# A change to a kernel

A Trainium2 kernel in Tile for eight cores. Each change is traced through the code before it is run; then its result is given, and at the end why.

## The inputs

From the reference program:

~~~python
kernel_name = 'mk_audio_tower_d1_tok_aud1d512_r4_2ed2b3'
~~~

The reference program's inputs, by name, type and shape, before any split over the cores:

~~~text
x: bfloat16 [64, 5000]
L0_tok_weight: bfloat16 [16, 5000, 128]
L0_tok_bias: bfloat16 [16, 128]
L0_tok_mask: bfloat16 [5000, 128]
L0_attn_W_dq: bfloat16 [128, 64]
L0_attn_W_uq: bfloat16 [64, 128]
L0_attn_W_qr: bfloat16 [64, 16]
L0_attn_W_dkv: bfloat16 [128, 85]
L0_attn_W_ukv: bfloat16 [85, 256]
L0_attn_W_kr: bfloat16 [128, 16]
L0_attn_W_o: bfloat16 [128, 128]
L0_attn_q_ln_g: bfloat16 [64]
L0_attn_q_ln_b: bfloat16 [64]
L0_attn_kv_ln_g: bfloat16 [85]
L0_attn_kv_ln_b: bfloat16 [85]
L0_ffn_gate_w: bfloat16 [64, 128]
L0_ffn_w1: bfloat16 [64, 128, 64]
L0_ffn_w3: bfloat16 [64, 128, 64]
L0_ffn_w2: bfloat16 [64, 64, 128]
L0_ffn_sw1: bfloat16 [128, 128]
L0_ffn_sw3: bfloat16 [128, 128]
L0_ffn_sw2: bfloat16 [128, 128]
~~~

## The kernel

This version passes the check below.

~~~python
import contextlib
import ml_dtypes
import numpy as np
from concourse import mybir, bass
A = ("core_a", "core_b", "hbm")
BF = mybir.dt.bfloat16
F32 = mybir.dt.float32
I32 = mybir.dt.int32
OP = mybir.AluOpType
ACT = mybir.ActivationFunctionType
AX = mybir.AxisListType
NEG = -1e30
SC = 1.0 / np.sqrt(18.0)
def input_shard_spec():
    return {
        "x": (None, A),
        "L0_tok_weight": (None, A, None),
        "L0_tok_mask": (A, None),
        "L0_ffn_w1": (A, None, None),
        "L0_ffn_w3": (A, None, None),
        "L0_ffn_w2": (A, None, None),
    }
def _tables():
    t = np.arange(128)
    pos = t % 16
    q = t[:, None] % 32
    k = np.arange(32)[None, :]
    allowed = (q // 16 == k // 16) & (k <= q)
    mb = np.where(allowed, 0.0, NEG).astype(np.float32)
    tok = t.reshape(16, 2, 4).transpose(1, 0, 2).reshape(-1)
    ut = (tok[:, None] < tok[None, :]).astype(np.float32)
    bt = np.concatenate([mb, mb, ut], 1)
    qt = np.ones((128, 128), np.float32)
    for p in range(128):
        c = p % 32
        if c in (16, 17):
            qt[p] = np.cos(pos)
        elif c in (18, 19):
            qt[p] = np.sin(pos)
    ft = np.concatenate([qt, np.cos(pos)[:, None], np.sin(pos)[:, None]], 1)
    place = np.zeros((32, 384), np.float32)
    for h in range(8):
        for c in range(2):
            place[2 * h + c, 32 * h + 16 + c] = 1.0
            place[16 + 2 * h + c, 32 * h + 18 + c] = 1.0
    low = np.zeros((8, 8 * 128), np.float32)
    for r in range(8):
        low[:r, r * 128:(r + 1) * 128] = 1.0
    b = ml_dtypes.bfloat16
    return bt.astype(b), ft.astype(np.float32), place.astype(b), low.astype(b)
def kernel(tc, ins, outs):
    nc = tc.nc
    out = outs[0]
    W = ins["L0_tok_weight"]
    bt_np, ft_np, place_np, low_np = _tables()
    bt_d = nc.inline_tensor(bt_np)
    ft_d = nc.inline_tensor(ft_np)
    place_d = nc.inline_tensor(place_np)
    low_d = nc.inline_tensor(low_np)
    pid = nc.sync.partition_id()
    ET = mybir.EngineType
    CH = [2, 3, 3, 2, 2, 1, 1, 1, 1]
    with tc.sbuf_pool(name="sb", bufs=1) as sb, \
         tc.psum_pool(name="psh", bufs=1) as psh, \
         tc.psum_pool(name="psm", bufs=2) as psm, \
         contextlib.ExitStack() as psd_open, \
         tc.manual_schedule(engines={ET.PE, ET.Activation, ET.DVE, ET.SP, ET.Pool}):
        psd = psd_open.enter_context(tc.psum_pool(name="psd", bufs=1))
        def T(shape, dt, name):
            return sb.tile(shape, dt, name=name)
        def misc(dt=F32):
            t = psm.tile([128, 512], F32, name="m")
            return t[:] if dt == F32 else t[:].bitcast(BF)
        dummy = psd.tile([128, 512], F32, name="dummy")
        h_ps = psh.tile([128, 512], F32, name="h")
        h = h_ps[:, 0:128]
        def halves(ap):
            return ap.rearrange("p (a k b) -> p k a b", k=2, b=4)
        zt = T([128, 128], BF, "zt")
        nc.vector.memset(zt[:], 0.0)
        def warm(n, cols=128):
            r = zt[:] if cols == 128 else zt[:].unsqueeze(1).broadcast_to([128, cols // 128, 128])
            for _ in range(n):
                nc.tensor.matmul(dummy[:, 0:cols], lhsT=zt[:], rhs=r, start=True, stop=True, skip_group_check=True)
        ident = T([128, 128], BF, "ident")
        nc.gpsimd.memset(ident[:], 1.0)
        nc.gpsimd.affine_select(ident[:], ident[:], pattern=[[-1, 128]], compare_op=OP.is_equal,
                                fill=0.0, base=0, channel_multiplier=1)
        ident = ident[:]
        xs = T([64, 625], BF, "xs")
        mk = T([125, 640], BF, "mk")
        nc.scalar.preload_act_table_set("abs_reciprocal_sqrt_and_small")
        wt = []
        e0 = 0
        for c, n in enumerate(CH):
            w = T([125, n, 640], BF, "w%d" % c)
            src = W[e0:e0 + n].rearrange("e (p j) d -> p e (j d)", p=125)
            nc.sync.dma_start(out=w[:], in_=src)
            wt.append(w)
            e0 += n
            if c == 0:
                nc.sync.dma_start(out=mk[:], in_=ins["L0_tok_mask"].rearrange("(p j) d -> p (j d)", p=125))
                nc.sync.dma_start(out=xs[:], in_=ins["x"][:, :])
        wraw = T([128, 213], BF, "wraw")
        kr = T([128, 16], BF, "kr")
        ukv = T([85, 256], BF, "ukv")
        uq = T([64, 128], BF, "uq")
        qr = T([64, 16], BF, "qr")
        wo = T([128, 128], BF, "wo")
        gw = T([64, 128], BF, "gw")
        bias = T([128, 128], BF, "bias")
        gbq = T([64, 2], BF, "gbq")
        gbk = T([117, 2], BF, "gbk")
        sw1 = T([128, 128], BF, "sw1")
        sw3 = T([128, 128], BF, "sw3")
        sw2 = T([128, 128], BF, "sw2")
        bt = T([128, 192], BF, "bt")
        ft = T([128, 130], F32, "ft")
        inv = T([128, 2], F32, "inv")
        wkr = T([117, 384], BF, "wkr")
        low = T([128, 128], BF, "low")
        call = T([128, 128], BF, "call")
        slm = T([128, 128], BF, "slm")
        sgs = T([128, 128], BF, "sgs")
        shift = T([128, 128], BF, "shift")
        zq = T([128, 65], BF, "zq")
        zk = T([128, 118], BF, "zk")
        vv = T([128, 8, 17], BF, "vv")
        GT = T([128, 128], BF, "GT")
        ones = T([128, 128], BF, "ones")
        eps = T([128, 1], F32, "eps")
        wqr = T([64, 8, 32], BF, "wqr")
        aq = T([64, 65], BF, "aq")
        ak = T([117, 118], BF, "ak")
        gbf = T([117, 4], F32, "gbf")
        pq = nc.gpsimd
        pq.memset(bias[:], 0.0)
        pq.dma_start(out=bias[0:16, :], in_=ins["L0_tok_bias"][:, :])
        pq.memset(gbk[:, 0:1], 1.0)
        pq.memset(gbk[:, 1:2], 0.0)
        pq.memset(shift[:], 1.0)
        pq.affine_select(shift[:], shift[:], pattern=[[-1, 128]], compare_op=OP.is_equal,
                         fill=0.0, base=1, channel_multiplier=1)
        pq.memset(zq[:, 0:1], 1.0)
        pq.memset(zk[:, 0:1], 1.0)
        pq.memset(vv[:, :, 16:17], 1.0)
        pq.memset(GT[:], 0.0)
        pq.memset(ones[:], 1.0)
        pq.memset(low[:], 0.0)
        pq.memset(call[:], 0.0)
        pq.memset(slm[:], 0.0)
        pq.memset(sgs[:], 0.0)
        pq.memset(eps[:], 1e-5)
        pq.memset(inv[:, 0:1], 1.0 / 64)
        pq.memset(inv[:, 1:2], 1.0 / 85)
        pq.memset(wqr[:], 0.0)
        pq.memset(wkr[0:85, :], 0.0)
        bias8 = T([128, 128], BF, "bias8")
        pq.tensor_scalar(bias8[:], bias[:], 0.125, None, op0=OP.mult)
        pq.dma_start(out=gbq[:, 0:1], in_=ins["L0_attn_q_ln_g"].rearrange("(p o) -> p o", o=1))
        pq.dma_start(out=gbq[:, 1:2], in_=ins["L0_attn_q_ln_b"].rearrange("(p o) -> p o", o=1))
        pq.dma_start(out=gbk[0:85, 0:1], in_=ins["L0_attn_kv_ln_g"].rearrange("(p o) -> p o", o=1))
        pq.dma_start(out=gbk[0:85, 1:2], in_=ins["L0_attn_kv_ln_b"].rearrange("(p o) -> p o", o=1))
        pq.dma_start(out=kr[:], in_=ins["L0_attn_W_kr"][:, :])
        pq.dma_start(out=qr[:], in_=ins["L0_attn_W_qr"][:, :])
        pq.dma_start(out=wkr[85:117, :], in_=place_d[:, :])
        pq.dma_start(out=wo[:], in_=ins["L0_attn_W_o"][:, :])
        dq = nc.sync
        dq.dma_start(out=wraw[:, 0:64], in_=ins["L0_attn_W_dq"][:, :])
        dq.dma_start(out=wraw[:, 64:149], in_=ins["L0_attn_W_dkv"][:, :])
        dq.dma_start(out=ukv[:], in_=ins["L0_attn_W_ukv"][:, :])
        dq.dma_start(out=uq[:], in_=ins["L0_attn_W_uq"][:, :])
        w1s = T([128, 8, 64], BF, "w1s")
        w3s = T([128, 8, 64], BF, "w3s")
        w2s = T([128, 2, 256], BF, "w2s")
        dq.dma_start(out=gw[:], in_=ins["L0_ffn_gate_w"][:, :])
        dq.dma_start(out=bt[:], in_=bt_d[:, :])
        dq.dma_start(out=w1s[:], in_=ins["L0_ffn_w1"].rearrange("e d h -> d e h"))
        dq.dma_start(out=ft[:], in_=ft_d[:, :])
        dq.dma_start(out=low[0:8, :], in_=low_d[:, bass.ds(pid * 128, 128)])
        mb2 = bt[:, 0:64]
        ut = bt[:, 64:192]
        qtab = ft[:, 0:128]
        cent = T([128, 129], BF, "cent")
        nc.vector.tensor_scalar(cent[:, 0:128], ident, -1.0 / 128, None, op0=OP.add)
        nc.vector.memset(cent[:, 128:129], 1.0 / 128)
        warm(5, 512)
        xT = T([125, 5, 64], BF, "xT")
        xtp = misc(BF)
        for j in range(5):
            nc.tensor.transpose(xtp[0:125, 64 * j:64 * j + 64], xs[:, j:j + 621:5], ident[0:64, 0:64])
        nc.scalar.copy(xT[:].rearrange("p a b -> p (a b)"), xtp[0:125, 0:320])
        mine = T([128, 64, 16], BF, "mine")
        esel = T([128, 64, 32], BF, "esel")
        krp = kr[:].rearrange("p (h c) -> p h c", c=2)
        def pairs(lo):
            return wraw[:, lo:lo + 16].rearrange("p (h c) -> p h c", c=2)
        e0 = 0
        with tc.psum_pool(name="psw", bufs=4) as psw:
            for c, n in enumerate(CH):
                nc.vector.tensor_tensor(wt[c][:], wt[c][:], mk[:].unsqueeze(1).broadcast_to([125, n, 640]), op=OP.mult)
                acc = psw.tile([128, 512], F32, name="acc")
                for i in range(n):
                    nc.tensor.matmul(acc[:, 64 * i:64 * i + 64], lhsT=bias8[:], rhs=ident[:, e0 + i:e0 + i + 1].broadcast_to([128, 64]),
                                     start=True, stop=False, skip_group_check=True)
                    for j in range(5):
                        nc.tensor.matmul(acc[:, 64 * i:64 * i + 64], lhsT=wt[c][:, i, 128 * j:128 * j + 128], rhs=xT[:, j, :],
                                         start=False, stop=(j == 4), skip_group_check=True)
                warm(2 * n if c < len(CH) - 2 else 0)
                nc.scalar.copy(mine[:, :, e0:e0 + n], acc[:, 0:64 * n].rearrange("p (e b) -> p b e", e=n))
                e0 += n
                if c == 1:
                    nc.scalar.mul(esel[:, 0:32, :], ident[:, 0:32].unsqueeze(2).broadcast_to([128, 32, 32]), 2.5)
                if c == 3:
                    nc.scalar.mul(esel[:, 32:64, :], ident[:, 32:64].unsqueeze(2).broadcast_to([128, 32, 32]), 2.5)
        every = T([128, 8, 128], BF, "every")
        w1 = T([128, 8, 512], BF, "w1")
        w3 = T([128, 8, 512], BF, "w3")
        w2 = T([128, 8, 512], BF, "w2")
        fin = [T([128, 512], BF, "fin%d" % k) for k in range(2)]
        cc_open = contextlib.ExitStack()
        cc = cc_open.enter_context(tc.collective(
            replica_groups=[list(range(8))], sems=5,
            shared_outs=[every[:], w1[:], w3[:], w2[:], call[0:8, 0:64], fin[0][:], fin[1][:]]))
        inc = cc.remote_dma_broadcast_einops(every[:], mine[:].rearrange("p b e -> p (b e)"), remote_sem=cc.sems[0],
                                             rearrange="R p (S f) -> S p R f")
        nc.gpsimd.tensor_copy(w3s[0:1, 0, 0:1], mine[0:1, 0, 15:16])
        for e in range(0, 8, 2):
            nc.sync.dma_start(out=w3s[:, e:e + 2, :], in_=ins["L0_ffn_w3"][e:e + 2].rearrange("e d h -> d e h"))
        for g in range(2):
            nc.sync.dma_start(out=w2s[:, g, :], in_=ins["L0_ffn_w2"][4 * g:4 * g + 4].rearrange("e (h j) d -> (e h) (j d)", j=2))
        for k, t in ((1, sw1), (3, sw3)):
            nc.sync.dma_start(out=t[:], in_=ins["L0_ffn_sw%d" % k][:, :])
        for k in range(2):
            nc.sync.dma_start(out=sw2[:, 64 * k:64 * k + 64], in_=ins["L0_ffn_sw2"][:, 64 * k:64 * k + 64])
        cc.wait_inc(cc.sems[0], inc, acquire=[every[:]])
        for k, src, dst in ((1, w1s, w1), (1, w3s, w3), (2, w2s, w2)):
            inc = cc.remote_dma_broadcast_einops(dst[:], src[:].rearrange("p a b -> p (a b)"), remote_sem=cc.sems[k],
                                                 repeat="R p f -> S p R f")
        cc.wait_inc(cc.sems[1], 2 * inc, acquire=[w1[:], w3[:]])
        nc.vector.tensor_copy(wraw[:, 149:165], kr[:])
        nc.vector.tensor_copy(pairs(165)[:, :, 0:1], krp[:, :, 1:2])
        nc.vector.tensor_scalar(pairs(165)[:, :, 1:2], krp[:, :, 0:1], -1.0, None, op0=OP.mult)
        nc.vector.tensor_scalar(pairs(181)[:, :, 0:1], krp[:, :, 1:2], -1.0, None, op0=OP.mult)
        nc.vector.tensor_copy(pairs(181)[:, :, 1:2], krp[:, :, 0:1])
        nc.vector.tensor_copy(wraw[:, 197:213], kr[:])
        nc.vector.tensor_copy(wkr[0:85, 0:256].rearrange("p (h c) -> p h c", c=32)[:, :, 0:16],
                       ukv[:, 0:128].rearrange("p (h c) -> p h c", c=16))
        nc.vector.tensor_copy(wkr[0:85, 256:384], ukv[:, 128:256])
        nc.vector.tensor_copy(wqr[:, :, 0:16], uq[:].rearrange("p (h c) -> p h c", c=16))
        qr3 = qr[:].rearrange("p (h c) -> p h c", c=2)
        nc.vector.tensor_copy(wqr[:, :, 16:18], qr3)
        nc.vector.tensor_copy(wqr[:, :, 18:20], qr3)
        wpp = misc()
        nc.tensor.matmul(wpp[:, 0:213], lhsT=cent[:, 0:128], rhs=wraw[:], start=True, stop=True)
        warm(13)
        nc.scalar.copy(gbf[:, 2:4], gbk[:])
        nc.scalar.mul(gbf[0:64, 0:1], gbq[:, 0:1], float(8.0 * SC))
        nc.scalar.activation(ak[:], shift[0:117, 0:118], ACT.Copy, scale=gbf[:, 2:3])
        nc.scalar.copy(ak[:, 0:1], gbk[:, 1:2])
        nc.scalar.activation(aq[:], shift[0:64, 0:65], ACT.Copy, scale=gbf[0:64, 0:1])
        nc.scalar.mul(aq[:, 0:1], gbq[:, 1:2], float(SC))
        wp = T([128, 213], BF, "wp")
        rs = T([128, 2], F32, "rs")
        nc.vector.reduce_sum(rs[:, 0:1], wpp[:, 0:64], axis=AX.X)
        nc.vector.reduce_sum(rs[:, 1:2], wpp[:, 64:149], axis=AX.X)
        nc.vector.tensor_copy(wp[:, 149:213], wpp[:, 149:213])
        nc.vector.tensor_tensor(rs[:], rs[:], inv[:], op=OP.mult)
        nc.vector.tensor_scalar(wp[:, 0:64], wpp[:, 0:64], rs[:, 0:1], 0.125, op0=OP.subtract, op1=OP.mult)
        nc.vector.tensor_scalar(wp[:, 64:149], wpp[:, 64:149], rs[:, 1:2], float(1 / np.sqrt(85.0)), op0=OP.subtract, op1=OP.mult)
        wkp = misc()
        nc.tensor.matmul(wkp[0:118, 0:384], lhsT=ak[:], rhs=wkr[:], start=True, stop=True)
        wk = T([118, 384], BF, "wk")
        nc.scalar.copy(wk[:], wkp[0:118, 0:384])
        psu_open = contextlib.ExitStack()
        psu = psu_open.enter_context(tc.psum_pool(name="psu", bufs=1))
        wqp = psu.tile([128, 512], F32, name="wqp")
        wq = T([65, 256], BF, "wq")
        htp = misc()
        for r in range(8):
            nc.tensor.matmul(htp[:, 0:128], lhsT=ident, rhs=every[:, r, :], start=(r == 0), stop=(r == 7))
        hT = T([128, 128], BF, "hT")
        nc.vector.tensor_copy(hT[:], htp[:, 0:128])
        with psu_open:
            hn = psu.tile([128, 512], F32, name="hn")[:, 0:128]
            for r in range(8):
                nc.tensor.matmul(hn, lhsT=every[:, r, :], rhs=cent[:, 0:128], start=(r == 0), stop=(r == 7))
            upq_t = psu.tile([128, 512], F32, name="upq")
            upk_t = psu.tile([128, 512], F32, name="upk")
            upq = upq_t[:, 0:64]
            upk = upk_t[:, 0:85]
            nc.tensor.matmul(upq, lhsT=hT[:], rhs=wp[:, 0:64], start=True, stop=True)
            upr = misc()[:, 0:64]
            nc.tensor.matmul(upr, lhsT=hT[:], rhs=wp[:, 149:213], start=True, stop=True, skip_group_check=True)
            nc.tensor.matmul(upk, lhsT=hT[:], rhs=wp[:, 64:149], start=True, stop=True)
            nc.tensor.matmul(wqp[0:65, 0:256], lhsT=aq[:], rhs=wqr[:].rearrange("p h c -> p (h c)"), start=True, stop=True, skip_group_check=True)
            warm(17)
            ss = T([128, 3], F32, "ss")
            ssh = T([128, 1], F32, "ssh")
            e1 = T([128, 1], F32, "e1")
            rr = T([128, 3], F32, "rr")
            t1 = T([128, 32], F32, "t1")
            xr = T([128, 32], F32, "xr")
            jk = T([128, 128], BF, "jk")
            hi = T([128, 128], BF, "hi")
            lo = T([128, 128], BF, "lo")
            nc.vector.tensor_scalar(t1[:], upr[:, 0:32], ft[:, 128:129], None, op0=OP.mult)
            nc.vector.tensor_copy(hi[:].rearrange("p (k a b) -> p k a b", k=2, b=4), halves(hT[:]))
            nc.scalar.activation(jk[:], hn, ACT.Square, accum_out=ssh[:])
            nc.scalar.activation(jk[:, 0:64], upq, ACT.Square, accum_out=ss[:, 0:1])
            nc.scalar.activation(jk[:, 0:85], upk[:, 0:85], ACT.Square, accum_out=ss[:, 1:2])
            nc.vector.tensor_scalar(e1[:], ssh[:], 1e-5 / 128, 1e-10, op0=OP.mult, op1=OP.add)
            nc.vector.tensor_scalar(ss[:, 2:3], ssh[:], (1 - 1e-5) / 128, 1e-5 * (1 - 1e-5), op0=OP.mult, op1=OP.add)
            nc.vector.scalar_tensor_tensor(xr[:], upr[:, 32:64], ft[:, 129:130], t1[:], op0=OP.mult, op1=OP.add)
            nc.vector.tensor_tensor(lo[:].rearrange("p (k a b) -> p k a b", k=2, b=4), halves(htp[:, 0:128]), halves(hT[:]), op=OP.subtract)
            nc.scalar.activation(rr[:], ss[:], ACT.Abs_reciprocal_sqrt, bias=e1[:])
            nc.vector.tensor_scalar(zk[:, 1:86], upk[:, 0:85], rr[:, 1:2], float(np.sqrt(85.0)), op0=OP.mult, op1=OP.mult)
            nc.scalar.activation(zq[:, 1:65], upq, ACT.Copy, scale=rr[:, 0:1])
            nc.scalar.preload_act_table_set("exp_and_others")
            nc.vector.tensor_scalar(zk[:, 86:118], xr[:], rr[:, 2:3], None, op0=OP.mult)
            nc.vector.tensor_copy(wq[:], wqp[0:65, 0:256])
        for k, t in enumerate((hi, lo)):
            nc.tensor.matmul(h, lhsT=t[:], rhs=cent[:, 0:128], start=(k == 0), stop=False, skip_group_check=True)
        ztk = misc(BF)
        ztq = misc(BF)
        nc.tensor.transpose(ztq[0:65, 0:128], zq[:], ident)
        nc.tensor.transpose(ztk[0:118, 0:128], zk[:], ident)
        zqT = T([65, 128], BF, "zqT")
        zkT = T([118, 128], BF, "zkT")
        nc.vector.tensor_copy(zqT[:], ztq[0:65, 0:128])
        nc.vector.tensor_copy(zkT[:], ztk[0:118, 0:128])
        qT = T([128, 2, 128], BF, "qT")
        kT = T([128, 2, 128], BF, "kT")
        with tc.psum_pool(name="pss", bufs=1) as pss:
            sc = pss.tile([128, 4, 512], F32, name="sc")
            kp = misc()
            qp = misc()
            for g in range(2):
                nc.tensor.matmul(qp[:, 128 * g:128 * g + 128], lhsT=wq[:, 128 * g:128 * g + 128], rhs=zqT[:], start=True, stop=True)
            for g in range(2):
                nc.tensor.matmul(kp[:, 128 * g:128 * g + 128], lhsT=wk[:, 128 * g:128 * g + 128], rhs=zkT[:], start=True, stop=True)
            vp = dummy[:, 256:384]
            nc.tensor.matmul(vp, lhsT=zkT[:], rhs=wk[:, 256:384], start=True, stop=True, skip_group_check=True)
            for hp in range(4):
                nc.tensor.matmul(sc[:, hp, 0:64], lhsT=ident, rhs=mb2, start=True, stop=False, skip_group_check=True)
            warm(3)
            nc.vector.tensor_tensor(qT[:], qp[:, 0:256].rearrange("p (g t) -> p g t", g=2),
                                    qtab.unsqueeze(1).broadcast_to([128, 2, 128]), op=OP.mult)
            nc.scalar.copy(kT[:].rearrange("p g t -> p (g t)"), kp[:, 0:256])
            for hg in range(2):
                for g in range(4):
                    for hp in range(4):
                        nc.tensor.matmul(sc[32 * g:32 * g + 32, hp, 32 * hg:32 * hg + 32],
                                         lhsT=qT[32 * hp:32 * hp + 32, hg, 32 * g:32 * g + 32],
                                         rhs=kT[32 * hp:32 * hp + 32, hg, 32 * g:32 * g + 32],
                                         start=False, stop=True, skip_group_check=True)
            nc.scalar.copy(vv[:, :, 0:16], vp.rearrange("p (h c) -> p h c", c=16))
            tp = misc()
            nc.tensor.matmul(tp[:, 0:129], lhsT=wo[:], rhs=cent[:], start=True, stop=True)
            nc.tensor.transpose(tp.bitcast(BF)[:, 512:576], gw[:], ident[0:64, 0:64])
            wog = T([128, 193], BF, "wog")
            woT = wog[:, 0:129]
            gT = wog[:, 129:193]
            nc.scalar.copy(wog[:, 0:129], tp[:, 0:129])
            nc.scalar.copy(wog[:, 129:193], tp.bitcast(BF)[:, 512:576])
            mx = T([128, 4, 2], F32, "mx")
            sh = T([128, 4, 2, 32], F32, "sh")
            pe = T([128, 2, 128], BF, "pe")
            pT = T([128, 2, 128], BF, "pT")
            s4 = sc[:, :, 0:64].rearrange("p a (b k) -> p a b k", b=2)
            nc.vector.reduce_max(mx[:], s4, axis=AX.X)
            for k in range(2):
                hs = slice(2 * k, 2 * k + 2)
                nc.vector.tensor_tensor(sh[:, hs], s4[:, hs], mx[:, hs].unsqueeze(3).broadcast_to([128, 2, 2, 32]), op=OP.subtract)
                nc.scalar.activation(pe[:, k, :], sh[:, hs].rearrange("p a b k -> p (a b k)"), ACT.Exp)
            nc.scalar.preload_act_table_set("abs_reciprocal_sqrt_and_small")
            for k in range(2):
                nc.vector.transpose(pT[:, k, :], pe[:, k, :])
            warm(17)
        op_ = misc()
        o3 = op_[:, 0:136].rearrange("p (h c) -> p h c", c=17)
        for hp in range(4):
            for hg in range(2):
                hh = 4 * hg + hp
                for g in range(4):
                    nc.tensor.matmul(o3[32 * g:32 * g + 32, hh, :],
                                     lhsT=pT[32 * g:32 * g + 32, hp // 2, ((hp % 2) * 2 + hg) * 32:((hp % 2) * 2 + hg) * 32 + 32],
                                     rhs=vv[32 * g:32 * g + 32, hh, :], start=True, stop=True)
        warm(8)
        rec = T([128, 8, 1], F32, "rec")
        nc.vector.reciprocal(rec[:], o3[:, :, 16:17])
        ob = T([128, 8, 16], BF, "ob")
        nc.vector.tensor_tensor(ob[:], o3[:, :, 0:16], rec[:].broadcast_to([128, 8, 16]), op=OP.mult)
        otp = misc(BF)
        nc.tensor.transpose(otp[:, 0:128], ob[:].rearrange("p h c -> p (h c)"), ident)
        warm(3)
        oT = T([128, 128], BF, "oT")
        nc.vector.tensor_copy(oT[:].rearrange("p (k a b) -> p k a b", k=2, b=4), halves(otp[:, 0:128]))
        nc.tensor.matmul(h, lhsT=oT[:], rhs=woT[:, 0:128], start=False, stop=False, skip_group_check=True)
        warm(18)
        ssq2 = T([128, 1], F32, "ssq2")
        r2 = T([128, 1], F32, "r2")
        hc = T([128, 128], BF, "hc")
        nc.scalar.activation(jk[:], h, ACT.Square, accum_out=ssq2[:])
        nc.scalar.activation(r2[:], ssq2[:], ACT.Abs_reciprocal_sqrt, bias=eps[:], scale=1.0 / 128)
        nc.scalar.preload_act_table_set("silu_and_others")
        nc.vector.tensor_copy(hc[:], h)
        dg = T([128, 128], BF, "dg")
        nc.vector.tensor_scalar(dg[:], ident, r2[:, 0:1], None, op0=OP.mult)
        xtp2 = misc()
        nc.tensor.matmul(xtp2[:, 0:128], lhsT=hc[:], rhs=dg[:], start=True, stop=True)
        for t, r in ((hi, cent[:, 128:129]), (lo, cent[:, 128:129]), (oT, wog[:, 128:129])):
            nc.tensor.matmul(h, lhsT=t[:], rhs=r.broadcast_to([128, 128]), start=False, stop=False, skip_group_check=True)
        warm(1)
        x2T = T([128, 128], BF, "x2T")
        nc.vector.tensor_copy(x2T[:], xtp2[:, 0:128])
        lg = misc()
        nc.tensor.matmul(lg[:, 0:64], lhsT=x2T[:], rhs=gT, start=True, stop=True)
        m8 = T([128, 8], F32, "m8")
        th = T([128, 64], F32, "th")
        sg = T([128, 64], F32, "sg")
        sel = T([128, 64], F32, "sel")
        gs = T([128, 1], F32, "gs")
        cnt = T([128, 64], BF, "cnt")
        sgT = T([64, 128], BF, "sgT")
        tv = T([128, 33, 128], BF, "tv")
        gb = T([128, 16, 128], BF, "gb")
        psd_open.close()
        with tc.psum_pool(name="psf", bufs=2) as psf, tc.psum_pool(name="psg", bufs=3) as psg:
            w1f = w1[:].rearrange("d r f -> d (r f)")
            w3f = w3[:].rearrange("d r f -> d (r f)")
            a_ps, c_ps, s_sb, c_in = {}, {}, {}, {}
            def wcol(w, q, i):
                g = 2 * q + i // 2
                return w[:, 256 * g + i % 2:256 * g + 256:2]
            def cols(q):
                return 128 if q == 8 else 512
            def tvq(q):
                return tv[:, 4 * q:4 * q + cols(q) // 128, :].rearrange("p a b -> p (a b)")
            def up(q, ps, pool, name, w, sw):
                ps[q] = pool.tile([128, 512], F32, name=name)
                for i in range(cols(q) // 128):
                    nc.tensor.matmul(ps[q][:, 128 * i:128 * i + 128], lhsT=sw[:] if q == 8 else wcol(w, q, i),
                                     rhs=x2T[:], start=True, stop=True)
            def PA(q):
                up(q, a_ps, psf, "a", w1f, sw1)
            def PC(q):
                up(q, c_ps, psg, "c", w3f, sw3)
                c_in[q] = c_ps[q]
            def S(q, lo=0, hi=None):
                hi = hi or cols(q)
                if q not in s_sb:
                    s_sb[q] = T([128, 512], BF, "s%d" % q)
                nc.scalar.activation(s_sb[q][:, lo:hi], a_ps[q][:, lo:hi], ACT.Silu)
            def CE(q):
                c_in[q] = T([128, 512], BF, "c%d" % q)
                nc.scalar.copy(c_in[q][:], c_ps[q][:])
            def M(q, eng=nc.vector, lo=0, hi=None):
                hi = hi or cols(q)
                eng.tensor_tensor(tvq(q)[:, lo:hi], s_sb[q][:, lo:hi], c_in[q][:, lo:hi], op=OP.mult)
            g_ps = {}
            def GP(b):
                g_ps[b] = misc()
                for i in range(4):
                    g = 4 * b + i
                    nc.tensor.matmul(g_ps[b][:, 128 * i:128 * i + 128],
                                     lhsT=esel[:, 4 * g:4 * g + 4, :].rearrange("p e h -> p (e h)"),
                                     rhs=GT[:], start=True, stop=True)
            def GE(b, lo=0, hi=4):
                nc.scalar.copy(gb[:, 4 * b + lo:4 * b + hi, :].rearrange("p a b -> p (a b)"), g_ps[b][:, 128 * lo:128 * hi])
            def GM(q, eng, lo=0, hi=2, direct=False):
                tq = tv[:, 4 * q + 2 * lo:4 * q + 2 * hi, :].rearrange("p (a j) t -> p a j t", j=2)
                if direct:
                    gq = g_ps[q // 2].rearrange("p (a t) -> p a t", t=128)[:, 2 * (q % 2) + lo:2 * (q % 2) + hi, :]
                else:
                    gq = gb[:, 2 * q + lo:2 * q + hi, :]
                eng.tensor_tensor(tq, tq, gq.unsqueeze(2).broadcast_to([128, hi - lo, 2, 128]), op=OP.mult)
            def D(q, tiles=range(4), last=False):
                for i in tiles:
                    g = 2 * q + i // 2
                    nc.tensor.matmul(h, lhsT=tv[:, 4 * q + i, :], rhs=w2[:, g // 2, 256 * (g % 2) + 128 * (i % 2):256 * (g % 2) + 128 * (i % 2) + 128],
                                     start=False, stop=(last and i == tiles[-1]), skip_group_check=True)
            def D8(last=False):
                nc.tensor.matmul(h, lhsT=tv[:, 32, :], rhs=sw2[:], start=False, stop=last, skip_group_check=True)
            V, P = nc.vector, nc.gpsimd
            nc.scalar.activation(th[:], lg[:, 0:64], ACT.Tanh, scale=0.5)
            PA(5)
            S(5)
            PA(1)
            PC(5)
            V.max(m8[:], lg[:, 0:64])
            PC(1)
            V.tensor_scalar(sg[:], th[:], 0.5, 0.5, op0=OP.mult, op1=OP.add)
            V.tensor_scalar(slm[:, 0:64], lg[:, 0:64], m8[:, 1:2], None, op0=OP.is_ge)
            S(1)
            V.tensor_tensor_reduce(out=sel[:], in0=sg[:], in1=slm[:, 0:64], scale=1.0, scalar=1e-20,
                                     op0=OP.mult, op1=OP.add, accum_out=gs[:])
            cp = misc()
            nc.tensor.matmul(cp[:, 0:64], lhsT=ones[:], rhs=slm[:, 0:64], start=True, stop=True)
            nc.scalar.copy(cnt[:], cp[:, 0:64])
            M(5, V, 0, 256)
            V.reciprocal(gs[:], gs[:])
            PA(0)
            PA(4)
            S(0)
            M(5, V, 256, 512)
            V.tensor_scalar(sgs[:, 0:64], sel[:], gs[:, 0:1], None, op0=OP.mult)
            M(1, V)
            PC(4)
            PC(0)
            inc2 = cc.remote_dma_broadcast_einops(call[0:8, 0:64], cnt[0:1, :], remote_sem=cc.sems[2], repeat="R p f -> S (R p) f")
            cc.wait_inc(cc.sems[2], inc + inc2, acquire=[w2[:], call[0:8, 0:64]])
            gtp = misc(BF)
            nc.tensor.transpose(gtp[:, 0:128], sgs[:], ident)
            S(4)
            pp = misc()
            nc.tensor.matmul(pp[:, 0:128], lhsT=slm[:], rhs=ut, start=True, stop=False)
            PA(3)
            nc.tensor.matmul(pp[:, 0:128], lhsT=call[:], rhs=low[:], start=False, stop=True)
            PA(2)
            V.tensor_copy(sgT[:], gtp[0:64, 0:128])
            CE(4)
            M(0, V, 0, 256)
            PC(3)
            S(3)
            V.scalar_tensor_tensor(GT[0:64, :], pp[0:64, 0:128], 256.0, sgT[:], op0=OP.is_lt, op1=OP.mult)
            GP(2)
            S(2)
            M(4, P, 256, 512)
            GE(2, 0, 2)
            M(0, V, 256, 512)
            M(3, V)
            M(4, P, 0, 256)
            PC(2)
            GP(0)
            PC(8)
            M(2, V)
            GE(2, 2, 4)
            GM(5, V)
            PA(7)
            PA(6)
            GP(1)
            GM(4, P)
            PC(6)
            GE(0)
            GM(0, V)
            S(7)
            PC(7)
            D(4, (0, 1))
            GM(2, V, direct=True)
            PA(8)
            D(5, (0, 1))
            S(6)
            CE(7)
            D(4, (2, 3))
            GP(3)
            D(2, (0, 1))
            GM(1, P, 0, 1)
            M(6, V)
            M(7, V)
            GE(1, 2, 4)
            GM(1, P, 1, 2)
            D(0, (2, 3))
            GE(3, 0, 2)
            D(2, (2, 3))
            D(1, (0, 1))
            GM(3, P, 1, 2)
            GM(3, P, 0, 1)
            D(1, (2, 3))
            GE(3, 2, 4)
            D(5, (2, 3))
            D(0, (0, 1))
            GM(6, V, 0, 1)
            GM(6, V, 1, 2)
            GM(7, V, 0, 1)
            GM(7, V, 1, 2)
            S(8)
            D(6, (0, 1))
            D(6, (2, 3))
            D(3, (2, 3))
            D(7, (0, 1))
            D(7, (2, 3))
            M(8)
            D(3, (0, 1))
            D8(last=True)
        ho = T([128, 128], BF, "ho")
        nc.scalar.copy(ho[:], h)
        o4 = out[:, :, :].rearrange("b e p -> (b e p)").rearrange("(q k f) -> k q f", q=128, k=2)
        for k in range(2):
            inc = cc.remote_dma_broadcast_einops(fin[k][:], ho[64 * k:64 * k + 64, :], remote_sem=cc.sems[3 + k],
                                                 repeat="R (a b) c -> S (R a) (b c)", sizes={"b": 4})
        for k in range(2):
            cc.wait_inc(cc.sems[3 + k], inc, acquire=[fin[k][:]])
        cc_open.close()
        for k in range(2):
            nc.sync.dma_start(out=o4[k], in_=fin[k][:])
~~~

## The check

Each version is built for the chip and then run in the instruction-level simulator with its race detector on. The run must end, and the outputs must be finite and agree with the reference within bounds. A version can fail by a data race, a semaphore race, a deadlock, NaN or inf, wrong values, a read of memory that it has not written, or a refusal by the build. The simulator fills memory that was never written with NaN and refuses most reads of bytes that still belong to an earlier tile. Tile gives a tile its slot at its first write; tiles of one tag take their slots in the order in which the code first writes them, while other ready work may be reordered; a deadlock over slots is found when the kernel is built.

## Change 1, to the kernel above

~~~diff
--- before.py
+++ after.py
@@ -120,13 +120,14 @@
         wkr = T([117, 384], BF, "wkr")
         low = T([128, 128], BF, "low")
         call = T([128, 128], BF, "call")
-        slm = T([128, 128], BF, "slm")
-        sgs = T([128, 128], BF, "sgs")
+        slm = T([128, 64], BF, "slm")
+        sgs = T([128, 64], F32, "sgs")
         shift = T([128, 128], BF, "shift")
         zq = T([128, 65], BF, "zq")
         zk = T([128, 118], BF, "zk")
         vv = T([128, 8, 17], BF, "vv")
-        GT = T([128, 128], BF, "GT")
+        GT = T([128, 64], BF, "GT")
+        grep = T([128, 64, 32], BF, "grep")
         ones = T([128, 128], BF, "ones")
         eps = T([128, 1], F32, "eps")
         wqr = T([64, 8, 32], BF, "wqr")
@@ -144,12 +145,9 @@
         pq.memset(zq[:, 0:1], 1.0)
         pq.memset(zk[:, 0:1], 1.0)
         pq.memset(vv[:, :, 16:17], 1.0)
-        pq.memset(GT[:], 0.0)
         pq.memset(ones[:], 1.0)
         pq.memset(low[:], 0.0)
         pq.memset(call[:], 0.0)
-        pq.memset(slm[:], 0.0)
-        pq.memset(sgs[:], 0.0)
         pq.memset(eps[:], 1e-5)
         pq.memset(inv[:, 0:1], 1.0 / 64)
         pq.memset(inv[:, 1:2], 1.0 / 85)
@@ -191,7 +189,6 @@
             nc.tensor.transpose(xtp[0:125, 64 * j:64 * j + 64], xs[:, j:j + 621:5], ident[0:64, 0:64])
         nc.scalar.copy(xT[:].rearrange("p a b -> p (a b)"), xtp[0:125, 0:320])
         mine = T([128, 64, 16], BF, "mine")
-        esel = T([128, 64, 32], BF, "esel")
         krp = kr[:].rearrange("p (h c) -> p h c", c=2)
         def pairs(lo):
             return wraw[:, lo:lo + 16].rearrange("p (h c) -> p h c", c=2)
@@ -209,10 +206,6 @@
                 warm(2 * n if c < len(CH) - 2 else 0)
                 nc.scalar.copy(mine[:, :, e0:e0 + n], acc[:, 0:64 * n].rearrange("p (e b) -> p b e", e=n))
                 e0 += n
-                if c == 1:
-                    nc.scalar.mul(esel[:, 0:32, :], ident[:, 0:32].unsqueeze(2).broadcast_to([128, 32, 32]), 2.5)
-                if c == 3:
-                    nc.scalar.mul(esel[:, 32:64, :], ident[:, 32:64].unsqueeze(2).broadcast_to([128, 32, 32]), 2.5)
         every = T([128, 8, 128], BF, "every")
         w1 = T([128, 8, 512], BF, "w1")
         w3 = T([128, 8, 512], BF, "w3")
@@ -422,7 +415,6 @@
         sel = T([128, 64], F32, "sel")
         gs = T([128, 1], F32, "gs")
         cnt = T([128, 64], BF, "cnt")
-        sgT = T([64, 128], BF, "sgT")
         tv = T([128, 33, 128], BF, "tv")
         gb = T([128, 16, 128], BF, "gb")
         psd_open.close()
@@ -459,13 +451,14 @@
                 hi = hi or cols(q)
                 eng.tensor_tensor(tvq(q)[:, lo:hi], s_sb[q][:, lo:hi], c_in[q][:, lo:hi], op=OP.mult)
             g_ps = {}
+            def GR(b, copy):
+                copy(grep[:, 16 * b:16 * b + 16, :], GT[:, 16 * b:16 * b + 16].unsqueeze(2).broadcast_to([128, 16, 32]))
             def GP(b):
-                g_ps[b] = misc()
+                g_ps[b] = misc(BF)[:, 0:512]
                 for i in range(4):
                     g = 4 * b + i
-                    nc.tensor.matmul(g_ps[b][:, 128 * i:128 * i + 128],
-                                     lhsT=esel[:, 4 * g:4 * g + 4, :].rearrange("p e h -> p (e h)"),
-                                     rhs=GT[:], start=True, stop=True)
+                    nc.tensor.transpose(g_ps[b][:, 128 * i:128 * i + 128],
+                                        grep[:, 4 * g:4 * g + 4, :].rearrange("p e h -> p (e h)"), ident)
             def GE(b, lo=0, hi=4):
                 nc.scalar.copy(gb[:, 4 * b + lo:4 * b + hi, :].rearrange("p a b -> p (a b)"), g_ps[b][:, 128 * lo:128 * hi])
             def GM(q, eng, lo=0, hi=2, direct=False):
@@ -484,105 +477,101 @@
                 nc.tensor.matmul(h, lhsT=tv[:, 32, :], rhs=sw2[:], start=False, stop=last, skip_group_check=True)
             V, P = nc.vector, nc.gpsimd
             nc.scalar.activation(th[:], lg[:, 0:64], ACT.Tanh, scale=0.5)
-            PA(5)
-            S(5)
             PA(1)
-            PC(5)
             V.max(m8[:], lg[:, 0:64])
+            S(1)
+            PA(4)
             PC(1)
             V.tensor_scalar(sg[:], th[:], 0.5, 0.5, op0=OP.mult, op1=OP.add)
-            V.tensor_scalar(slm[:, 0:64], lg[:, 0:64], m8[:, 1:2], None, op0=OP.is_ge)
-            S(1)
-            V.tensor_tensor_reduce(out=sel[:], in0=sg[:], in1=slm[:, 0:64], scale=1.0, scalar=1e-20,
+            S(4)
+            V.tensor_scalar(slm[:], lg[:, 0:64], m8[:, 1:2], None, op0=OP.is_ge)
+            PC(0)
+            pp = misc()
+            nc.tensor.matmul(pp[:, 0:64], lhsT=ut, rhs=slm[:], start=True, stop=False)
+            V.tensor_tensor_reduce(out=sel[:], in0=sg[:], in1=slm[:], scale=1.0, scalar=1e-20,
                                      op0=OP.mult, op1=OP.add, accum_out=gs[:])
             cp = misc()
-            nc.tensor.matmul(cp[:, 0:64], lhsT=ones[:], rhs=slm[:, 0:64], start=True, stop=True)
+            nc.tensor.matmul(cp[:, 0:64], lhsT=ones[:], rhs=slm[:], start=True, stop=True)
+            PA(5)
             nc.scalar.copy(cnt[:], cp[:, 0:64])
-            M(5, V, 0, 256)
-            V.reciprocal(gs[:], gs[:])
-            PA(0)
-            PA(4)
-            S(0)
-            M(5, V, 256, 512)
-            V.tensor_scalar(sgs[:, 0:64], sel[:], gs[:, 0:1], None, op0=OP.mult)
-            M(1, V)
+            CE(0)
             PC(4)
-            PC(0)
+            S(5)
             inc2 = cc.remote_dma_broadcast_einops(call[0:8, 0:64], cnt[0:1, :], remote_sem=cc.sems[2], repeat="R p f -> S (R p) f")
             cc.wait_inc(cc.sems[2], inc + inc2, acquire=[w2[:], call[0:8, 0:64]])
-            gtp = misc(BF)
-            nc.tensor.transpose(gtp[:, 0:128], sgs[:], ident)
-            S(4)
-            pp = misc()
-            nc.tensor.matmul(pp[:, 0:128], lhsT=slm[:], rhs=ut, start=True, stop=False)
+            PA(0)
+            M(1, V)
+            V.reciprocal(gs[:], gs[:])
+            PC(5)
+            M(4, V)
+            V.tensor_scalar(sgs[:], sel[:], gs[:, 0:1], 2.5, op0=OP.mult, op1=OP.mult)
+            PC(3)
+            S(0, 256, 512)
+            S(0, 0, 256)
+            nc.tensor.matmul(pp[:, 0:64], lhsT=low[:], rhs=call[:, 0:64], start=False, stop=True)
             PA(3)
-            nc.tensor.matmul(pp[:, 0:128], lhsT=call[:], rhs=low[:], start=False, stop=True)
+            PC(2)
+            M(5, V, 0, 256)
+            V.scalar_tensor_tensor(GT[:], pp[:, 0:64], 256.0, sgs[:], op0=OP.is_lt, op1=OP.mult)
+            M(0, P, 256, 512)
+            M(0, P, 0, 256)
+            M(5, V, 256, 512)
+            GR(2, V.tensor_copy)
             PA(2)
-            V.tensor_copy(sgT[:], gtp[0:64, 0:128])
-            CE(4)
-            M(0, V, 0, 256)
-            PC(3)
+            PC(7)
+            GR(1, V.tensor_copy)
+            GP(2)
+            CE(3)
+            PC(8)
+            GR(3, V.tensor_copy)
             S(3)
-            V.scalar_tensor_tensor(GT[0:64, :], pp[0:64, 0:128], 256.0, sgT[:], op0=OP.is_lt, op1=OP.mult)
-            GP(2)
+            GR(0, V.tensor_copy)
             S(2)
-            M(4, P, 256, 512)
-            GE(2, 0, 2)
-            M(0, V, 256, 512)
-            M(3, V)
-            M(4, P, 0, 256)
-            PC(2)
+            GM(4, V, direct=True)
+            PA(6)
+            CE(2)
+            S(6)
+            GM(5, V, direct=True)
             GP(0)
-            PC(8)
-            M(2, V)
-            GE(2, 2, 4)
-            GM(5, V)
+            CE(7)
             PA(7)
-            PA(6)
+            D(4, (0, 1))
+            S(7, 256, 512)
+            GM(1, V, direct=True)
+            PC(6)
+            M(3, P)
+            GM(0, V, direct=True)
             GP(1)
-            GM(4, P)
-            PC(6)
-            GE(0)
-            GM(0, V)
-            S(7)
-            PC(7)
-            D(4, (0, 1))
+            PA(8)
+            D(5, (2, 3))
+            S(7, 0, 256)
+            M(6, V)
+            D(4, (2, 3))
+            GM(3, V, direct=True)
+            D(0, (0, 1))
+            S(8)
+            D(5, (0, 1))
+            D(1, (2, 3))
+            M(2, P)
+            M(7, P, 256, 512)
+            GP(3)
+            M(7, P, 0, 256)
             GM(2, V, direct=True)
-            PA(8)
-            D(5, (0, 1))
-            S(6)
-            CE(7)
-            D(4, (2, 3))
-            GP(3)
+            GM(6, V, direct=True)
+            D(0, (2, 3))
+            D(3, (0, 1))
+            D(3, (2, 3))
+            M(8)
+            D(1, (0, 1))
+            D(2, (2, 3))
+            GM(7, V, 1, 2, direct=True)
             D(2, (0, 1))
-            GM(1, P, 0, 1)
-            M(6, V)
-            M(7, V)
-            GE(1, 2, 4)
-            GM(1, P, 1, 2)
-            D(0, (2, 3))
-            GE(3, 0, 2)
-            D(2, (2, 3))
-            D(1, (0, 1))
-            GM(3, P, 1, 2)
-            GM(3, P, 0, 1)
-            D(1, (2, 3))
-            GE(3, 2, 4)
-            D(5, (2, 3))
-            D(0, (0, 1))
-            GM(6, V, 0, 1)
-            GM(6, V, 1, 2)
-            GM(7, V, 0, 1)
-            GM(7, V, 1, 2)
-            S(8)
+            D(6, (2, 3))
+            GM(7, V, 0, 1, direct=True)
             D(6, (0, 1))
-            D(6, (2, 3))
-            D(3, (2, 3))
-            D(7, (0, 1))
+            D8()
             D(7, (2, 3))
-            M(8)
-            D(3, (0, 1))
-            D8(last=True)
+            D(7, (0, 1), last=True)
         ho = T([128, 128], BF, "ho")
         nc.scalar.copy(ho[:], h)
         o4 = out[:, :, :].rearrange("b e p -> (b e p)").rearrange("(q k f) -> k q f", q=128, k=2)
~~~

### Trace

1. The hunks, in order.
- `slm` and `GT` shrink to [128,64] BF; `sgs` becomes [128,64] F32; `grep` [128,64,32] BF is new.
- Memsets of `GT`, `slm` and `sgs` go.
- `esel` and its two `nc.scalar.mul` fills go.
- `sgT` goes; `gb` stays declared.
- `GR` is new; `GP` transposes `grep` into a BF view of tag "m".
- The tail is reordered: PA on psf "a" (2 slots), PC on psg "c" (3), `pp`, `cp` and `g_ps` on "m" (2). `gtp` and all GE calls go. The `sems[2]` send and wait stay.

2. Removed memsets: does anything read bytes they covered? `V.tensor_scalar(slm[:], lg[:, 0:64], ...)` writes all 64 columns on 128 partitions, before the `pp`, reduce and `cp` reads. `sgs[:]` is written whole from `sel` and `gs`, and `GT[:]` whole by `scalar_tensor_tensor`. `call` and `low` keep their memsets, so rows 8..127 are zero when `low[:]` and `call[:, 0:64]` serve as K=128 operands.

3. Removed names. `esel`, `sgT` and `gtp` have no reader left. `GE` names `gb` but is never called, so `gb` is a tile without a write; a slot is given at first write, so it takes none. No instruction touches it.

4. Is the algebra kept? Old `pp[e,t]` was the sum over p of slm[p,e]*ut[p,t]. New `lhsT=ut, rhs=slm[:]` gives pp[t,e], the same sum transposed, [128,64]. The second matmul, `lhsT=low[:]`, `rhs=call[:, 0:64]`, adds sum over r of low[r,t]*call[r,e], also the transpose. The counts are integers up to 128 per core, exact in BF. `GT[t,e] = (pp<256)*sgs`, where `sgs` carries the factor 2.5 formerly in `esel`. Transposing `grep[t,(e h)]` gives GT[t,e] at row 32e'+h, column t, which is what `esel` and old `GT` produced. Only BF rounding moves.

5. GR ranges: GR(b) writes experts 16b..16b+15; GP(b), i=0..3, reads 4g..4g+3 with g=4b+i, so for b=2 it reads 32..47, exactly GR(2). GR order is 2,1,3,0. GP(2) follows GR(2), GP(0) follows GR(0), GP(1) follows GR(1), GP(3) follows GR(3). The source [128,16,1] broadcasts to [128,16,32], matching the destination.

6. Legality of the transposes: input BF, output BF, identity BF. The Trainium skill's PSUM page says a transpose writes the input dtype, two 2-byte elements to a word; unit step, even runs of 128 and starts at 256i bytes put every pair on an aligned word. The four fill 1024 bytes of one bank. Each clears the bank's bits, but nothing accumulates there, so the earlier columns' data stays.

7. Direct GM: `g_ps[b]` is [128,512] BF, viewed as [128,4,128]. For q=5, slice 2:4, broadcast to [128,2,2,128], equals `tq` tiles 20..23. One PSUM input and one SBUF input on VectorE, SBUF output. A BF read of PSUM is allowed. Every GM call now goes to V, so GpSimd never meets PSUM through GM.

8. Do the P multiplications touch PSUM? M(0), M(3), M(2) and M(7) run on P. CE(0), CE(3), CE(2) and CE(7) each precede them and set `c_in` to an SBUF tile, so all operands are SBUF. M(1), M(4), M(5), M(6) and M(8) run on V with one PSUM input.

9. Slots of "m". Sequence: xtp2, lg, pp, cp, g2, g0, g1, g3. `pp` takes xtp2's slot after the x2T copy. `cp` takes lg's after `th`, `max` and `is_ge`, all earlier. g2 and g0 reuse pp and cp: pp's last reader is GT, cp's is the `cnt` copy, both earlier. g1 needs g2 free: `GM(4, V, direct=True)` and `GM(5, ...)` both stand before GP(1). g3 needs g0 free: GM(1) and GM(0) stand before GP(3). No cycle.

10. Slots of "a". Order 1,4,5,0,3,2,6,7,8. PA(5) needs S(1); PA(0), S(4); PA(3), S(5); PA(2), both halves of S(0); PA(6), S(3); PA(7), S(2); PA(8), S(6). Each is written earlier in the code.

11. Slots of "c". Order 1,0,4,5,3,2,7,8,6. PC(5) needs c1 (M(1)) or c0 (CE(0)); PC(3) the other; PC(2) needs c4 (M(4)). PC(7) needs both M(5) halves; PC(8) needs CE(3); PC(6) needs CE(2) or CE(7). All stand earlier. Could cross-engine in-order queues still interlock? Every wait points to a line earlier in the same program order, so a cycle cannot form.

12. The remote part: `cnt` comes from `cp`, then the send, then `cc.wait_inc(cc.sems[2], inc + inc2, ...)`, unchanged. The second `pp` matmul reads `call` after that acquire, and the first D after it reads `w2`. No matmul of other data falls into pp's bank between start and stop; cp holds the other slot.

13. Coverage. M: 1, 4, 5 (two halves), 0 (two), 6, 3, 2, 7 (two), 8. GM: 4,5,1,0,3,2,6 and both halves of 7. D order: D(4,(0,1)) after GM(4); D(5,(2,3)) after GM(5); the first D(0) after GM(0); D(1,(2,3)) after GM(1); D(3) after GM(3); D(2) after GM(2); D(6) after GM(6). `GM(7, V, 1, 2)` and `GM(7, V, 0, 1)` precede D(7). Each of 0..7 has both (0,1) and (2,3), and D8 comes after `M(8)`. `stop` falls on tile 1 of D(7,(0,1)), the last matmul into h.

14. In-place order: could GM run before M on another engine? GM(3) reads and writes tiles of `tv` written by `M(3, P)`, a traced dependency that Tile orders; likewise 0, 2 and 7. S(7, 256, 512) and S(7, 0, 256) together cover what M(7) reads.

15. Space: `grep` replaces `esel` (4096 bytes each), two extra c tiles add 2048, others shrink. PSUM pools remain 1+2+2+3 = 8 banks.

16. Weighed: no certain or schedule-dependent fault found. The riskiest new access is the transposes of g1 and g3 into reused "m" slots, closed by the GM pairs standing before GP(1) and GP(3). The written-nowhere `gb` is a small residual doubt. The forecast is a pass.

Verdict before the run: it passes the check (chance of passing: 88 in 100).

### Result

The version passed the check.

## Why change 1 passed

A near version was refused by the build:

~~~text
AssertionError: matmul output must be fp32 out.dtype=bfloat16
~~~

From that version to this one (the hunks that bear on the fault; 6 others are left out):

~~~diff
--- before.py
+++ after.py
@@ -439,5 +431,5 @@
                 return tv[:, 4 * q:4 * q + cols(q) // 128, :].rearrange("p a b -> p (a b)")
             def up(q, ps, pool, name, w, sw):
-                ps[q] = pool.tile([128, 512], F32 if name == "a" else BF, name=name)
+                ps[q] = pool.tile([128, 512], F32, name=name)
                 for i in range(cols(q) // 128):
                     nc.tensor.matmul(ps[q][:, 128 * i:128 * i + 128], lhsT=sw[:] if q == 8 else wcol(w, q, i),
@@ -460,11 +452,12 @@
                 eng.tensor_tensor(tvq(q)[:, lo:hi], s_sb[q][:, lo:hi], c_in[q][:, lo:hi], op=OP.mult)
             g_ps = {}
+            def GR(b, copy):
+                copy(grep[:, 16 * b:16 * b + 16, :], GT[:, 16 * b:16 * b + 16].unsqueeze(2).broadcast_to([128, 16, 32]))
             def GP(b):
                 g_ps[b] = misc(BF)[:, 0:512]
                 for i in range(4):
                     g = 4 * b + i
-                    nc.tensor.matmul(g_ps[b][:, 128 * i:128 * i + 128],
-                                     lhsT=esel[:, 4 * g:4 * g + 4, :].rearrange("p e h -> p (e h)"),
-                                     rhs=GT[:], start=True, stop=True)
+                    nc.tensor.transpose(g_ps[b][:, 128 * i:128 * i + 128],
+                                        grep[:, 4 * g:4 * g + 4, :].rearrange("p e h -> p (e h)"), ident)
             def GE(b, lo=0, hi=4):
                 nc.scalar.copy(gb[:, 4 * b + lo:4 * b + hi, :].rearrange("p a b -> p (a b)"), g_ps[b][:, 128 * lo:128 * hi])
~~~

The change could most easily have broken in `GP`. There `g_ps[b] = misc(BF)[:, 0:512]` makes TensorE write bf16 into PSUM. What keeps this legal is the instruction under it: `nc.tensor.transpose(..., grep[...], ident)` instead of `nc.tensor.matmul`. The rule comes from the Trainium skill's PSUM page, and the message agrees: on trn2 TensorE output is fp32, except that a transpose writes its input dtype. `grep`, `ident` and the view are all bf16. Each piece is 128 unit-step elements starting at a multiple of 256 bytes, so every pair fills an aligned word.

The near version was refused with `matmul output must be fp32 out.dtype=bfloat16`. It had two places that match. `up` chose `F32 if name == "a" else BF`, which gave the "c" tiles bf16 as matmul outputs, and `GP` ran `nc.tensor.matmul` into the same bf16 view. The message does not name the line; it is likely the first `PC` call, since in both printed orders a `PC` call comes before the first `GP` call; the near version's own order is not shown. With only that one mended, `GP` should be refused in turn (not run). The passing version has `F32` in `up` and a transpose in `GP`. The kernel before the change was protected by fp32 in both, since it used `misc()` in `GP`.

The trace in hindsight. The forecast was right, and step 6 decided it: the output is bf16 and legal because the instruction is a transpose. Steps 9 to 11 recount correctly: two "a" slots, three "c" slots and two "m" slots, each reuse after its readers in the code. Step 13's pairs for D also hold, with `stop` on tile 1 of `D(7, (0, 1), last=True)`.

One small false step: 15 says "others shrink", but `sgs` stays at 256 bytes per partition (128 bf16 before, 64 fp32 now); `slm` and `GT` do shrink.

The pass settles, for the build and the simulator, the doubt over `gb`, a tile that nothing writes, and the "m" reuse by `GP(1)` and `GP(3)`.

To carry over. When a matmul into PSUM is replaced by a transpose, or its output tile changes dtype, check each TensorE output against its instruction: on trn2 a matmul must write fp32, while a transpose writes its input's dtype.
